# A change to a kernel

A Trainium2 kernel in Tile for eight cores. Each change is traced through the code before it is run; then its result is given, and at the end why.

## The inputs

From the reference program:

~~~python
kernel_name = 'mk_flamingo_gated_d1_seqx_r8_667950'
~~~

The reference program's inputs, by name, type and shape, before any split over the cores:

~~~text
x: bfloat16 [4, 256, 256]
ctx_512: bfloat16 [4, 256, 64]
g_xattn: bfloat16 [1]
g_ffn: bfloat16 [1]
L0_xattn_W_k: bfloat16 [64, 64]
L0_xattn_b_k: bfloat16 [64]
L0_xattn_ln_gamma: bfloat16 [256]
L0_xattn_ln_beta: bfloat16 [256]
L0_ffn_gate_w: bfloat16 [256, 8]
L0_ffn_gate_b: bfloat16 [8]
L0_ffn_w1: bfloat16 [8, 256, 1024]
L0_ffn_b1: bfloat16 [8, 1024]
L0_ffn_w2: bfloat16 [8, 1024, 256]
L0_ffn_b2: bfloat16 [8, 256]
~~~

## The kernel

This version passes the check below.

~~~python
from concourse import bass, mybir
F32 = mybir.dt.float32
BF16 = mybir.dt.bfloat16
ACT = mybir.ActivationFunctionType
ALU = mybir.AluOpType
AX = mybir.AxisListType
NB, S, D, F, E = 4, 256, 256, 1024, 8
LE = 4
P = 128
def input_shard_spec():
    return {
        "x": (("core_a", "core_b"), None, None),
        "ctx_512": (("core_a", "core_b"), None, None),
        "L0_ffn_w1": ("hbm", None, None),
        "L0_ffn_b1": ("hbm", None),
        "L0_ffn_w2": ("hbm", None, None),
        "L0_ffn_b2": ("hbm", None),
    }
def kernel(tc, ins, outs):
    nc = tc.nc
    ins = {k: h[tuple(slice(None) for _ in h.shape)] for k, h in ins.items()}
    x_d, ctx_d = ins["x"], ins["ctx_512"]
    out = outs[0][:, :, :]
    v, a, g, pe = nc.vector, nc.scalar, nc.gpsimd, nc.tensor
    with (
        tc.sbuf_pool(name="const", bufs=1) as cp,
        tc.sbuf_pool(name="work", bufs=2) as wp,
        tc.psum_pool(name="ps", bufs=4) as psa,
        tc.psum_pool(name="po", bufs=4) as pso,
    ):
        x_sb = cp.tile([P, 2, D], BF16, name="x_sb")
        ctx_sb = cp.tile([P, 2, 64], BF16, name="ctx_sb")
        wk_sb = cp.tile([64, 64], BF16, name="wk_sb")
        gam = cp.tile([64, 256], BF16, name="gam")
        bet = cp.tile([P, 256], BF16, name="bet")
        gg = cp.tile([P, 2], BF16, name="gg")
        b1r = cp.tile([32, P], BF16, name="b1r")
        b2r = cp.tile([LE, D], BF16, name="b2r")
        gw = cp.tile([P, 2, E], BF16, name="gw")
        gb = cp.tile([1, E], BF16, name="gb")
        w1 = [cp.tile([P, 2, F], BF16, name=f"w1_{e}") for e in range(LE)]
        w2 = [cp.tile([P, 8, D], BF16, name=f"w2_{e}") for e in range(LE)]
        a.dma_start(out=ctx_sb[:], in_=ctx_d[0].rearrange("(t p) d -> p t d", p=P))
        nc.sync.dma_start(out=x_sb[:, 0, :], in_=x_d[0, 0:P, :])
        nc.sync.dma_start(out=x_sb[:, 1, :], in_=x_d[0, P:S, :])
        a.dma_start(out=wk_sb[:], in_=ins["L0_xattn_W_k"])
        nc.sync.dma_start(out=gam[:], in_=ins["L0_xattn_ln_gamma"].unsqueeze(0).broadcast_to([64, 256]))
        a.dma_start(out=bet[:], in_=ins["L0_xattn_ln_beta"].unsqueeze(0).broadcast_to([P, 256]))
        pid = g.partition_id()
        hb = pid % 2
        gwd = ins["L0_ffn_gate_w"].rearrange("(k p) e -> p k e", p=P)
        gbd = ins["L0_ffn_gate_b"].unsqueeze(0)
        g.dma_start(out=gw[:, :, 0:LE], in_=gwd[:, :, bass.ds(hb * LE, LE)])
        g.dma_start(out=gw[:, :, LE:E], in_=gwd[:, :, bass.ds(LE - hb * LE, LE)])
        g.dma_start(out=gb[:, 0:LE], in_=gbd[:, bass.ds(hb * LE, LE)])
        g.dma_start(out=gb[:, LE:E], in_=gbd[:, bass.ds(LE - hb * LE, LE)])
        g.dma_start(out=gg[:, 0:1], in_=ins["g_xattn"].unsqueeze(0).broadcast_to([P, 1]))
        g.dma_start(out=gg[:, 1:2], in_=ins["g_ffn"].unsqueeze(0).broadcast_to([P, 1]))
        g.dma_start(out=b1r[:], in_=ins["L0_ffn_b1"].rearrange("e (c p) -> (e c) p", p=P))
        g.dma_start(out=b2r[:], in_=ins["L0_ffn_b2"])
        for e in range(LE):
            nc.sync.dma_start(out=w1[e][:], in_=ins["L0_ffn_w1"][e].rearrange("(k p) f -> p k f", p=P))
            nc.sync.dma_start(out=w2[e][:], in_=ins["L0_ffn_w2"][e].rearrange("(c p) d -> p c d", p=P))
        ident = cp.tile([P, P], BF16, name="ident")
        g.memset(ident[:], 0.0)
        g.affine_select(out=ident[:], in_=ident[:], compare_op=ALU.not_equal, fill=1.0,
                        base=0, pattern=[[-1, P]], channel_multiplier=1)
        cen = cp.tile([P, 2, 256], BF16, name="cen")
        g.memset(cen[:], -1.0 / 256)
        for jt in range(2):
            g.affine_select(out=cen[:, jt, :], in_=cen[:, jt, :], compare_op=ALU.not_equal,
                            fill=255.0 / 256, base=jt * P, pattern=[[-1, 256]], channel_multiplier=1)
        ones = cp.tile([1, P], BF16, name="ones")
        v.memset(ones[:], 1.0)
        tg = cp.tile([P, 2], F32, name="tg")
        tg0 = cp.tile([P, 2], F32, name="tg0")
        eps = cp.tile([P, 1], F32, name="eps")
        v.memset(eps[:], 1e-5)
        a.preload_act_table_set("natural_log_exp_and_others")
        a.activation(tg0[:], gg[:], ACT.Exp, scale=2.0)
        v.tensor_scalar(tg0[:], tg0[:], 1.0, None, ALU.add)
        v.reciprocal(tg0[:], tg0[:])
        v.tensor_scalar(tg[:], tg0[:], -2.0, 1.0, ALU.mult, ALU.add)
        ctxc_ps = psa.tile([P, 2, 64], F32, name="ctxc_ps", tag="a")
        for jt in range(2):
            for k in range(2):
                pe.matmul(ctxc_ps[:, jt, :], cen[:, k, jt * P:(jt + 1) * P], ctx_sb[:, k, :], start=k == 0, stop=k == 1)
        ctxc = cp.tile([P, 2, 64], BF16, name="ctxc")
        a.copy(ctxc[:], ctxc_ps[:])
        cT_ps = psa.tile([64, 256], F32, name="cT_ps", tag="a")
        for k in range(2):
            pe.matmul(cT_ps[:], ctx_sb[:, k, :], cen[:, k, :], start=k == 0, stop=k == 1)
        cT = cp.tile([64, 256], BF16, name="cT")
        v.tensor_copy(cT[:], cT_ps[:])
        g_ps = psa.tile([64, 64], F32, name="g_ps", tag="a")
        pe.matmul(g_ps[:], wk_sb[:], wk_sb[:], start=True, stop=True)
        gram = cp.tile([64, 64], BF16, name="gram")
        a.copy(gram[:], g_ps[:])
        t_ps = psa.tile([64, 256], F32, name="t_ps", tag="a")
        pe.matmul(t_ps[:], gram[:], cT[:], start=True, stop=True)
        t2 = cp.tile([64, 2, 256], BF16, name="t2")
        a.copy(t2[:, 0, :], t_ps[:])
        v.tensor_tensor(t2[:, 1, :], t_ps[:], gam[:], ALU.mult)
        b1_ps = psa.tile([P, 32], BF16, name="b1_ps", tag="a")
        pe.transpose(b1_ps[:], b1r[:], ident[:32, :32])
        b1 = cp.tile([P, 32], F32, name="b1")
        a.copy(b1[:], b1_ps[:])
        hT = cp.tile([P, 2, S], BF16, name="hT")
        acc = [cp.tile([P, D], F32, name=f"acc{t}") for t in range(2)]
        comb = [cp.tile([P, E], F32, name=f"comb{t}") for t in range(2)]
        for t in range(2):
            xt = x_sb[:, t, :]
            xT_ps = psa.tile([P, 2, P], BF16, name="xT_ps", tag="a")
            for jt in range(2):
                pe.transpose(xT_ps[:, jt, :], x_sb[:, t, jt * P:(jt + 1) * P], ident[:])
            xT = wp.tile([P, 2, P], BF16, name="xT")
            v.tensor_copy(xT[:], xT_ps[:])
            st = wp.tile([P, 6], F32, name="st")
            mv = wp.tile([P, 2], F32, name="mv")
            v.bn_stats(st[:], xt)
            v.bn_aggr(mv[:], st[:])
            epx = wp.tile([P, 1], F32, name="epx")
            v.tensor_scalar(epx[:], mv[:, 1:2], 1e-5, 256e-6, ALU.add, ALU.mult)
            o_ps = psa.tile([64, P], F32, name="o_ps", tag="a")
            for jt in range(2):
                pe.matmul(o_ps[:], ctxc[:, jt, :], xT[:, jt, :], start=jt == 0, stop=jt == 1)
            oT = wp.tile([64, P], BF16, name="oT")
            a.copy(oT[:], o_ps[:])
            z_ps = pso.tile([P, 2, 256], F32, name="z_ps", tag="o")
            pe.matmul(z_ps[:], oT[:], t2[:], start=True, stop=True)
            sz = wp.tile([P, 6], F32, name="sz")
            mz = wp.tile([P, 2], F32, name="mz")
            v.bn_stats(sz[:], z_ps[:, 0, :])
            v.bn_aggr(mz[:], sz[:])
            rs = wp.tile([P, 1], F32, name="rs")
            a.activation(rs[:], mz[:, 1:2], ACT.Ln, bias=epx[:])
            a.activation(rs[:], rs[:], ACT.Exp, scale=-0.5)
            u = wp.tile([P, 256], F32, name="u")
            v.scalar_tensor_tensor(u[:], z_ps[:, 1, :], rs[:], bet[:], ALU.mult, ALU.add)
            nm = wp.tile([P, 1], F32, name="nm")
            v.tensor_reduce(nm[:], u[:], AX.X, ALU.max, negate=True)
            ex = wp.tile([P, 256], F32, name="ex")
            sm = wp.tile([P, 1], F32, name="sm")
            a.activation(ex[:], u[:], ACT.Exp, bias=nm[:], accum_out=sm[:])
            v.reciprocal(sm[:], sm[:])
            v.tensor_scalar(sm[:], sm[:], tg[:, 0:1], None, ALU.mult)
            x1 = wp.tile([P, 256], F32, name="x1")
            v.scalar_tensor_tensor(x1[:], ex[:], sm[:], xt, ALU.mult, ALU.add)
            s1 = wp.tile([P, 6], F32, name="s1")
            m1 = wp.tile([P, 2], F32, name="m1")
            v.bn_stats(s1[:], x1[:])
            v.bn_aggr(m1[:], s1[:])
            r1 = wp.tile([P, 1], F32, name="r1")
            a.activation(r1[:], m1[:, 1:2], ACT.Ln, bias=eps[:])
            a.activation(r1[:], r1[:], ACT.Exp, scale=-0.5)
            h = wp.tile([P, 256], BF16, name="h")
            v.tensor_scalar(h[:], x1[:], m1[:, 0:1], r1[:], ALU.subtract, ALU.mult)
            hT_ps = psa.tile([P, 2, P], BF16, name="hT_ps", tag="a")
            for k in range(2):
                pe.transpose(hT_ps[:, k, :], h[:, k * P:(k + 1) * P], ident[:])
            v.tensor_copy(hT[:, :, t * P:(t + 1) * P], hT_ps[:])
            l_ps = psa.tile([P, E], F32, name="l_ps", tag="a")
            for k in range(2):
                pe.matmul(l_ps[:], hT[:, k, t * P:(t + 1) * P], gw[:, k, :], start=k == 0, stop=False)
            pe.matmul(l_ps[:], ones[:], gb[:], start=False, stop=True)
            lg = wp.tile([P, E], F32, name="lg")
            v.tensor_copy(lg[:], l_ps[:])
            mx = wp.tile([P, 8], F32, name="mx")
            v.max(mx[:], lg[:])
            nh = wp.tile([P, 1], F32, name="nh")
            v.tensor_scalar(nh[:], mx[:, 0:1], mx[:, 1:2], -0.5, ALU.add, ALU.mult)
            th = wp.tile([P, E], F32, name="th")
            a.activation(th[:], lg[:], ACT.Tanh, bias=nh[:])
            hf = wp.tile([P, 1], F32, name="hf")
            v.tensor_scalar(hf[:], tg[:, 1:2], 0.5, None, ALU.mult)
            v.tensor_scalar(th[:], th[:], 1.0, hf[:], ALU.add, ALU.mult)
            v.scalar_tensor_tensor(comb[t][:], lg[:], mx[:, 1:2], th[:], ALU.is_ge, ALU.mult)
            cb = wp.tile([P, LE], BF16, name="cb")
            v.tensor_copy(cb[:], comb[t][:, 0:LE])
            cb_ps = psa.tile([LE, P], BF16, name="cb_ps", tag="a")
            pe.transpose(cb_ps[:], cb[:], ident[:])
            cbT = wp.tile([LE, P], BF16, name="cbT")
            a.copy(cbT[:], cb_ps[:])
            bb_ps = pso.tile([P, D], F32, name="bb_ps", tag="o")
            pe.matmul(bb_ps[:], cbT[:], b2r[:], start=True, stop=True)
            v.scalar_tensor_tensor(acc[t][:], x1[:], 0.5, bb_ps[:], ALU.mult, ALU.add)
        y = [cp.tile([P, D], BF16, name=f"y{t}") for t in range(2)]
        hid = [cp.tile([P, 8, S], BF16, name=f"hid{e}") for e in range(LE)]
        def up(e):
            for c2 in range(4):
                ph = psa.tile([P, 2, S], F32, name="ph", tag="a")
                for c in range(2):
                    ft = c2 * 2 + c
                    for k in range(2):
                        pe.matmul(ph[:, c, :], w1[e][:, k, ft * P:(ft + 1) * P], hT[:, k, :], start=k == 0, stop=k == 1)
                    a.activation(hid[e][:, ft, :], ph[:, c, :], ACT.Gelu_apprx_tanh, bias=b1[:, e * 8 + ft:e * 8 + ft + 1])
        def down(e):
            for t in range(2):
                po = pso.tile([P, D], F32, name="po", tag="o")
                for ft in range(8):
                    pe.matmul(po[:], hid[e][:, ft, t * P:(t + 1) * P], w2[e][:, ft, :], start=ft == 0, stop=ft == 7)
                dst = acc[t] if e < LE - 1 else y[t]
                v.scalar_tensor_tensor(dst[:], po[:], comb[t][:, e:e + 1], acc[t][:], ALU.mult, ALU.add)
        up(0)
        for e in range(1, LE):
            up(e)
            down(e - 1)
        down(LE - 1)
        every = [cp.tile([P, 8, D], BF16, name=f"every{t}") for t in range(2)]
        fin = [cp.tile([P, 4, D], BF16, name=f"fin{t}") for t in range(2)]
        with tc.collective(replica_groups=[list(range(8))], shared_outs=[every[0][:], every[1][:]], sems=2) as cc:
            for t in range(2):
                cc.remote_dma_broadcast_einops(every[t][:], y[t][:], remote_sem=cc.sems[t], repeat="R p f -> S p R f")
            for t in range(2):
                cc.wait_inc(cc.sems[t], 16, acquire=[every[t][:]])
        for t in range(2):
            ev = every[t][:].rearrange("p (b h) d -> p b h d", h=2)
            v.tensor_tensor(fin[t][:], ev[:, :, 0, :], ev[:, :, 1, :], ALU.add)
            nc.sync.dma_start(out=out[:, t * P:(t + 1) * P, :].rearrange("b p d -> p b d"), in_=fin[t][:])
~~~

## The check

Each version is built for the chip and then run in the instruction-level simulator with its race detector on. The run must end, and the outputs must be finite and agree with the reference within bounds. A version can fail by a data race, a semaphore race, a deadlock, NaN or inf, wrong values, a read of memory that it has not written, or a refusal by the build. The simulator fills memory that was never written with NaN and refuses most reads of bytes that still belong to an earlier tile. Tile gives a tile its slot at its first write; tiles of one tag take their slots in the order in which the code first writes them, while other ready work may be reordered; a deadlock over slots is found when the kernel is built. The race detector takes semaphore waits and drains, with what follows from them, as order. Queue order serves between TensorE's matmuls and transposes, except in the row-tile case below; on another engine it does not order a compute instruction's write after an earlier compute instruction's read, whatever the distance. It also counts as data races, when nothing orders them, two engines on one PSUM bank and 32-partition quadrant, reads included; two matmuls from different row tiles of one tiling mode into one bank and quadrant; and two Pool instructions in which different Q7 cores both read or both write the same 16 partitions, the cores being counted from each operand's start partition. A wait on an engine's compute instruction covers its earlier compute instructions. Most reads of SBUF or PSUM bytes last written under another tensor's name are refused, padding included.

## Change 1, to the kernel above

~~~diff
--- before.py
+++ after.py
@@ -1,9 +1,12 @@
+import ml_dtypes
+import numpy as np
 from concourse import bass, mybir
 F32 = mybir.dt.float32
 BF16 = mybir.dt.bfloat16
 ACT = mybir.ActivationFunctionType
 ALU = mybir.AluOpType
 AX = mybir.AxisListType
+ENG = mybir.EngineType
 NB, S, D, F, E = 4, 256, 256, 1024, 8
 LE = 4
 P = 128
@@ -21,17 +24,21 @@
     ins = {k: h[tuple(slice(None) for _ in h.shape)] for k, h in ins.items()}
     x_d, ctx_d = ins["x"], ins["ctx_512"]
     out = outs[0][:, :, :]
-    v, a, g, pe = nc.vector, nc.scalar, nc.gpsimd, nc.tensor
+    v, a, g, pe, sp = nc.vector, nc.scalar, nc.gpsimd, nc.tensor, nc.sync
+    ident_d = nc.inline_tensor(np.eye(P, dtype=ml_dtypes.bfloat16), name="ident_const")
     with (
         tc.sbuf_pool(name="const", bufs=1) as cp,
         tc.sbuf_pool(name="work", bufs=2) as wp,
         tc.psum_pool(name="ps", bufs=4) as psa,
-        tc.psum_pool(name="po", bufs=4) as pso,
+        tc.psum_pool(name="po", bufs=3) as pso,
+        tc.psum_pool(name="pw", bufs=1) as psw,
+        tc.manual_schedule(engines={ENG.PE, ENG.Activation, ENG.DVE, ENG.SP, ENG.Pool}),
     ):
         x_sb = cp.tile([P, 2, D], BF16, name="x_sb")
         ctx_sb = cp.tile([P, 2, 64], BF16, name="ctx_sb")
         wk_sb = cp.tile([64, 64], BF16, name="wk_sb")
-        gam = cp.tile([64, 256], BF16, name="gam")
+        ident = cp.tile([P, P], BF16, name="ident")
+        gam = cp.tile([P, 256], BF16, name="gam")
         bet = cp.tile([P, 256], BF16, name="bet")
         gg = cp.tile([P, 2], BF16, name="gg")
         b1r = cp.tile([32, P], BF16, name="b1r")
@@ -40,12 +47,16 @@
         gb = cp.tile([1, E], BF16, name="gb")
         w1 = [cp.tile([P, 2, F], BF16, name=f"w1_{e}") for e in range(LE)]
         w2 = [cp.tile([P, 8, D], BF16, name=f"w2_{e}") for e in range(LE)]
-        a.dma_start(out=ctx_sb[:], in_=ctx_d[0].rearrange("(t p) d -> p t d", p=P))
-        nc.sync.dma_start(out=x_sb[:, 0, :], in_=x_d[0, 0:P, :])
-        nc.sync.dma_start(out=x_sb[:, 1, :], in_=x_d[0, P:S, :])
-        a.dma_start(out=wk_sb[:], in_=ins["L0_xattn_W_k"])
-        nc.sync.dma_start(out=gam[:], in_=ins["L0_xattn_ln_gamma"].unsqueeze(0).broadcast_to([64, 256]))
-        a.dma_start(out=bet[:], in_=ins["L0_xattn_ln_beta"].unsqueeze(0).broadcast_to([P, 256]))
+        sp.dma_start(out=ctx_sb[:], in_=ctx_d[0].rearrange("(t p) d -> p t d", p=P))
+        sp.dma_start(out=wk_sb[:], in_=ins["L0_xattn_W_k"])
+        sp.dma_start(out=ident[:], in_=ident_d[:, :])
+        sp.dma_start(out=x_sb[:, 0, :], in_=x_d[0, 0:P, :])
+        sp.dma_start(out=x_sb[:, 1, :], in_=x_d[0, P:S, :])
+        sp.dma_start(out=gam[:], in_=ins["L0_xattn_ln_gamma"].unsqueeze(0).broadcast_to([P, 256]))
+        sp.dma_start(out=bet[:], in_=ins["L0_xattn_ln_beta"].unsqueeze(0).broadcast_to([P, 256]))
+        g.dma_start(out=gg[:, 0:1], in_=ins["g_xattn"].unsqueeze(0).broadcast_to([P, 1]))
+        g.dma_start(out=gg[:, 1:2], in_=ins["g_ffn"].unsqueeze(0).broadcast_to([P, 1]))
+        g.dma_start(out=b1r[:], in_=ins["L0_ffn_b1"].rearrange("e (c p) -> (e c) p", p=P))
         pid = g.partition_id()
         hb = pid % 2
         gwd = ins["L0_ffn_gate_w"].rearrange("(k p) e -> p k e", p=P)
@@ -54,158 +65,199 @@
         g.dma_start(out=gw[:, :, LE:E], in_=gwd[:, :, bass.ds(LE - hb * LE, LE)])
         g.dma_start(out=gb[:, 0:LE], in_=gbd[:, bass.ds(hb * LE, LE)])
         g.dma_start(out=gb[:, LE:E], in_=gbd[:, bass.ds(LE - hb * LE, LE)])
-        g.dma_start(out=gg[:, 0:1], in_=ins["g_xattn"].unsqueeze(0).broadcast_to([P, 1]))
-        g.dma_start(out=gg[:, 1:2], in_=ins["g_ffn"].unsqueeze(0).broadcast_to([P, 1]))
-        g.dma_start(out=b1r[:], in_=ins["L0_ffn_b1"].rearrange("e (c p) -> (e c) p", p=P))
         g.dma_start(out=b2r[:], in_=ins["L0_ffn_b2"])
         for e in range(LE):
-            nc.sync.dma_start(out=w1[e][:], in_=ins["L0_ffn_w1"][e].rearrange("(k p) f -> p k f", p=P))
-            nc.sync.dma_start(out=w2[e][:], in_=ins["L0_ffn_w2"][e].rearrange("(c p) d -> p c d", p=P))
-        ident = cp.tile([P, P], BF16, name="ident")
-        g.memset(ident[:], 0.0)
-        g.affine_select(out=ident[:], in_=ident[:], compare_op=ALU.not_equal, fill=1.0,
-                        base=0, pattern=[[-1, P]], channel_multiplier=1)
-        cen = cp.tile([P, 2, 256], BF16, name="cen")
-        g.memset(cen[:], -1.0 / 256)
-        for jt in range(2):
-            g.affine_select(out=cen[:, jt, :], in_=cen[:, jt, :], compare_op=ALU.not_equal,
-                            fill=255.0 / 256, base=jt * P, pattern=[[-1, 256]], channel_multiplier=1)
+            sp.dma_start(out=w1[e][:], in_=ins["L0_ffn_w1"][e].rearrange("(k p) f -> p k f", p=P))
+            sp.dma_start(out=w2[e][:], in_=ins["L0_ffn_w2"][e].rearrange("(c p) d -> p c d", p=P))
+        a.preload_act_table_set("natural_log_exp_and_others")
+        negj = cp.tile([P, 256], BF16, name="negj")
+        v.memset(negj[:], -1.0 / 256)
         ones = cp.tile([1, P], BF16, name="ones")
         v.memset(ones[:], 1.0)
+        eps = cp.tile([P, 1], F32, name="eps")
+        v.memset(eps[:], 1e-5)
+        warm_ps = psw.tile([P, 256], F32, name="warm_ps")
+        def warm(n):
+            for _ in range(n):
+                pe.matmul(warm_ps[:], negj[:, 0:P], negj[:], start=True, stop=True)
+        warm(8)
+        ctxm_ps = psa.tile([P, 64], F32, name="ctxm_ps", tag="a")
+        for k in range(2):
+            pe.matmul(ctxm_ps[:], negj[:, 0:P], ctx_sb[:, k, :], start=k == 0, stop=k == 1)
+        cT_ps = psa.tile([64, 256], F32, name="cT_ps", tag="a")
+        for k in range(2):
+            pe.matmul(cT_ps[:], ctx_sb[:, k, :], negj[:], start=k == 0, stop=False)
+        g_ps = pso.tile([64, 64], F32, name="g_ps", tag="o")
+        pe.matmul(g_ps[:], wk_sb[:], wk_sb[:], start=True, stop=True)
+        for k in range(2):
+            pe.matmul(cT_ps[:, k * P:(k + 1) * P], ctx_sb[:, k, :], ident[:], start=False, stop=k == 1)
+        ctxc = cp.tile([P, 2, 64], BF16, name="ctxc")
+        v.tensor_tensor(ctxc[:], ctx_sb[:], ctxm_ps[:].unsqueeze(1).broadcast_to([P, 2, 64]), ALU.add)
+        gram = cp.tile([64, 64], BF16, name="gram")
+        a.copy(gram[:], g_ps[:])
+        cT = cp.tile([64, 256], BF16, name="cT")
+        v.tensor_copy(cT[:], cT_ps[:])
+        xT_ps, xT, o_ps, oT, z_ps = [], [], [], [], []
+        for t in range(2):
+            xT_ps.append(psa.tile([P, 2, P], BF16, name=f"xT_ps{t}", tag="a"))
+            xT.append(cp.tile([P, 2, P], BF16, name=f"xT{t}"))
+            oT.append(cp.tile([64, P], BF16, name=f"oT{t}"))
+        mv = cp.tile([P, 2, 2], F32, name="mv")
+        st = cp.tile([P, 2, 6], F32, name="st")
+        epx = cp.tile([P, 2], F32, name="epx")
+        def x_transposes(t):
+            for jt in range(2):
+                pe.transpose(xT_ps[t][:, jt, :], x_sb[:, t, jt * P:(jt + 1) * P], ident[:])
+        def x_stats(t):
+            v.bn_stats(st[:, t, :], x_sb[:, t, :])
+            v.bn_aggr(mv[:, t, :], st[:, t, :])
+            v.tensor_scalar(epx[:, t:t + 1], mv[:, t, 1:2], 1e-5, 256e-6, ALU.add, ALU.mult)
+        def o_mm(t):
+            o_ps.append(psa.tile([64, P], F32, name=f"o_ps{t}", tag="a"))
+            for jt in range(2):
+                pe.matmul(o_ps[t][:], ctxc[:, jt, :], xT[t][:, jt, :], start=jt == 0, stop=jt == 1)
+        t_ps = pso.tile([64, 256], F32, name="t_ps", tag="o")
+        t2 = cp.tile([64, 2, 256], BF16, name="t2")
+        x_transposes(0)
+        pe.matmul(t_ps[:], gram[:], cT[:], start=True, stop=True)
+        a.copy(xT[0][:], xT_ps[0][:])
+        x_transposes(1)
+        v.bn_stats(st[:, 0, :], x_sb[:, 0, :])
+        v.tensor_tensor(t2[:, 1, :], t_ps[:], gam[0:64, :], ALU.mult)
+        a.copy(t2[:, 0, :], t_ps[:])
+        o_mm(0)
+        v.tensor_copy(oT[0][:], o_ps[0][:])
+        a.copy(xT[1][:], xT_ps[1][:])
+        o_mm(1)
+        v.bn_aggr(mv[:, 0, :], st[:, 0, :])
+        v.tensor_scalar(epx[:, 0:1], mv[:, 0, 1:2], 1e-5, 256e-6, ALU.add, ALU.mult)
+        for t in range(2):
+            z_ps.append(pso.tile([P, 2, 256], F32, name=f"z_ps{t}", tag="o"))
+            pe.matmul(z_ps[t][:], oT[t][:], t2[:], start=True, stop=True)
+        v.tensor_copy(oT[1][:], o_ps[1][:])
+        x_stats(1)
+        b1_ps = psa.tile([P, 32], BF16, name="b1_ps", tag="a")
+        pe.transpose(b1_ps[:], b1r[:], ident[:32, :32])
+        b1 = cp.tile([P, 32], F32, name="b1")
+        warm(30)
+        def col(name):
+            return [cp.tile([P, 1], F32, name=f"{name}{t}") for t in range(2)]
+        def wide(name, dt=F32):
+            return [cp.tile([P, 256], dt, name=f"{name}{t}") for t in range(2)]
+        sz, rs, nmx, sm, s1, r1 = (col(n) for n in ("sz", "rs", "nmx", "sm", "s1", "r1"))
+        u, ex, x1, h = wide("u"), wide("ex"), wide("x1"), wide("h", BF16)
+        junk = cp.tile([P, 256], F32, name="junk")
         tg = cp.tile([P, 2], F32, name="tg")
         tg0 = cp.tile([P, 2], F32, name="tg0")
-        eps = cp.tile([P, 1], F32, name="eps")
-        v.memset(eps[:], 1e-5)
-        a.preload_act_table_set("natural_log_exp_and_others")
+        tgn = cp.tile([P, 1], F32, name="tgn")
+        nm1 = cp.tile([P, 2], F32, name="nm1")
+        for t in range(2):
+            a.activation(junk[:], z_ps[t][:, 0, :], ACT.Square, accum_out=sz[t][:])
+            a.activation(rs[t][:], sz[t][:], ACT.Ln, scale=1.0 / 256, bias=epx[:, t:t + 1])
+            a.activation(rs[t][:], rs[t][:], ACT.Exp, scale=-0.5)
         a.activation(tg0[:], gg[:], ACT.Exp, scale=2.0)
+        a.copy(b1[:], b1_ps[:])
+        for t in range(2):
+            v.scalar_tensor_tensor(u[t][:], z_ps[t][:, 1, :], rs[t][:], bet[:], ALU.mult, ALU.add)
+            v.tensor_reduce(nmx[t][:], u[t][:], AX.X, ALU.max, negate=True)
+            a.activation(ex[t][:], u[t][:], ACT.Exp, bias=nmx[t][:], accum_out=sm[t][:])
         v.tensor_scalar(tg0[:], tg0[:], 1.0, None, ALU.add)
         v.reciprocal(tg0[:], tg0[:])
         v.tensor_scalar(tg[:], tg0[:], -2.0, 1.0, ALU.mult, ALU.add)
-        ctxc_ps = psa.tile([P, 2, 64], F32, name="ctxc_ps", tag="a")
-        for jt in range(2):
+        v.tensor_scalar(tgn[:], tg[:, 0:1], 1.0 / 256, None, ALU.mult)
+        v.tensor_scalar(nm1[:], mv[:, :, 0], tgn[:], -1.0, ALU.add, ALU.mult)
+        for t in range(2):
+            v.reciprocal(sm[t][:], sm[t][:])
+            v.tensor_scalar(sm[t][:], sm[t][:], tg[:, 0:1], None, ALU.mult)
+            v.scalar_tensor_tensor(x1[t][:], ex[t][:], sm[t][:], x_sb[:, t, :], ALU.mult, ALU.add)
+            a.activation(junk[:], x1[t][:], ACT.Square, bias=nm1[:, t:t + 1], accum_out=s1[t][:])
+            a.activation(r1[t][:], s1[t][:], ACT.Ln, scale=1.0 / 256, bias=eps[:])
+            a.activation(r1[t][:], r1[t][:], ACT.Exp, scale=-0.5)
+        a.preload_act_table_set("gelu_apprx_tanh_and_others")
+        hT = cp.tile([P, 2, S], BF16, name="hT")
+        def h_tile(t):
+            v.tensor_scalar(h[t][:], x1[t][:], nm1[:, t:t + 1], r1[t][:], ALU.add, ALU.mult)
+            hT_ps = pso.tile([P, 2, P], BF16, name=f"hT_ps{t}", tag="o")
             for k in range(2):
-                pe.matmul(ctxc_ps[:, jt, :], cen[:, k, jt * P:(jt + 1) * P], ctx_sb[:, k, :], start=k == 0, stop=k == 1)
-        ctxc = cp.tile([P, 2, 64], BF16, name="ctxc")
-        a.copy(ctxc[:], ctxc_ps[:])
-        cT_ps = psa.tile([64, 256], F32, name="cT_ps", tag="a")
-        for k in range(2):
-            pe.matmul(cT_ps[:], ctx_sb[:, k, :], cen[:, k, :], start=k == 0, stop=k == 1)
-        cT = cp.tile([64, 256], BF16, name="cT")
-        v.tensor_copy(cT[:], cT_ps[:])
-        g_ps = psa.tile([64, 64], F32, name="g_ps", tag="a")
-        pe.matmul(g_ps[:], wk_sb[:], wk_sb[:], start=True, stop=True)
-        gram = cp.tile([64, 64], BF16, name="gram")
-        a.copy(gram[:], g_ps[:])
-        t_ps = psa.tile([64, 256], F32, name="t_ps", tag="a")
-        pe.matmul(t_ps[:], gram[:], cT[:], start=True, stop=True)
-        t2 = cp.tile([64, 2, 256], BF16, name="t2")
-        a.copy(t2[:, 0, :], t_ps[:])
-        v.tensor_tensor(t2[:, 1, :], t_ps[:], gam[:], ALU.mult)
-        b1_ps = psa.tile([P, 32], BF16, name="b1_ps", tag="a")
-        pe.transpose(b1_ps[:], b1r[:], ident[:32, :32])
-        b1 = cp.tile([P, 32], F32, name="b1")
-        a.copy(b1[:], b1_ps[:])
-        hT = cp.tile([P, 2, S], BF16, name="hT")
-        acc = [cp.tile([P, D], F32, name=f"acc{t}") for t in range(2)]
-        comb = [cp.tile([P, E], F32, name=f"comb{t}") for t in range(2)]
-        for t in range(2):
-            xt = x_sb[:, t, :]
-            xT_ps = psa.tile([P, 2, P], BF16, name="xT_ps", tag="a")
-            for jt in range(2):
-                pe.transpose(xT_ps[:, jt, :], x_sb[:, t, jt * P:(jt + 1) * P], ident[:])
-            xT = wp.tile([P, 2, P], BF16, name="xT")
-            v.tensor_copy(xT[:], xT_ps[:])
-            st = wp.tile([P, 6], F32, name="st")
-            mv = wp.tile([P, 2], F32, name="mv")
-            v.bn_stats(st[:], xt)
-            v.bn_aggr(mv[:], st[:])
-            epx = wp.tile([P, 1], F32, name="epx")
-            v.tensor_scalar(epx[:], mv[:, 1:2], 1e-5, 256e-6, ALU.add, ALU.mult)
-            o_ps = psa.tile([64, P], F32, name="o_ps", tag="a")
-            for jt in range(2):
-                pe.matmul(o_ps[:], ctxc[:, jt, :], xT[:, jt, :], start=jt == 0, stop=jt == 1)
-            oT = wp.tile([64, P], BF16, name="oT")
-            a.copy(oT[:], o_ps[:])
-            z_ps = pso.tile([P, 2, 256], F32, name="z_ps", tag="o")
-            pe.matmul(z_ps[:], oT[:], t2[:], start=True, stop=True)
-            sz = wp.tile([P, 6], F32, name="sz")
-            mz = wp.tile([P, 2], F32, name="mz")
-            v.bn_stats(sz[:], z_ps[:, 0, :])
-            v.bn_aggr(mz[:], sz[:])
-            rs = wp.tile([P, 1], F32, name="rs")
-            a.activation(rs[:], mz[:, 1:2], ACT.Ln, bias=epx[:])
-            a.activation(rs[:], rs[:], ACT.Exp, scale=-0.5)
-            u = wp.tile([P, 256], F32, name="u")
-            v.scalar_tensor_tensor(u[:], z_ps[:, 1, :], rs[:], bet[:], ALU.mult, ALU.add)
-            nm = wp.tile([P, 1], F32, name="nm")
-            v.tensor_reduce(nm[:], u[:], AX.X, ALU.max, negate=True)
-            ex = wp.tile([P, 256], F32, name="ex")
-            sm = wp.tile([P, 1], F32, name="sm")
-            a.activation(ex[:], u[:], ACT.Exp, bias=nm[:], accum_out=sm[:])
-            v.reciprocal(sm[:], sm[:])
-            v.tensor_scalar(sm[:], sm[:], tg[:, 0:1], None, ALU.mult)
-            x1 = wp.tile([P, 256], F32, name="x1")
-            v.scalar_tensor_tensor(x1[:], ex[:], sm[:], xt, ALU.mult, ALU.add)
-            s1 = wp.tile([P, 6], F32, name="s1")
-            m1 = wp.tile([P, 2], F32, name="m1")
-            v.bn_stats(s1[:], x1[:])
-            v.bn_aggr(m1[:], s1[:])
-            r1 = wp.tile([P, 1], F32, name="r1")
-            a.activation(r1[:], m1[:, 1:2], ACT.Ln, bias=eps[:])
-            a.activation(r1[:], r1[:], ACT.Exp, scale=-0.5)
-            h = wp.tile([P, 256], BF16, name="h")
-            v.tensor_scalar(h[:], x1[:], m1[:, 0:1], r1[:], ALU.subtract, ALU.mult)
-            hT_ps = psa.tile([P, 2, P], BF16, name="hT_ps", tag="a")
+                pe.transpose(hT_ps[:, k, :], h[t][:, k * P:(k + 1) * P], ident[:])
+            v.tensor_copy(hT[:, :, t * P:(t + 1) * P], hT_ps[:])
+        acc = wide("acc")
+        y = wide("y", BF16)
+        hid = [cp.tile([P, 8, S], BF16, name=f"hid{e}") for e in range(LE)]
+        def up_mm(ph, e, ft, t0, n):
             for k in range(2):
-                pe.transpose(hT_ps[:, k, :], h[:, k * P:(k + 1) * P], ident[:])
-            v.tensor_copy(hT[:, :, t * P:(t + 1) * P], hT_ps[:])
-            l_ps = psa.tile([P, E], F32, name="l_ps", tag="a")
-            for k in range(2):
-                pe.matmul(l_ps[:], hT[:, k, t * P:(t + 1) * P], gw[:, k, :], start=k == 0, stop=False)
-            pe.matmul(l_ps[:], ones[:], gb[:], start=False, stop=True)
-            lg = wp.tile([P, E], F32, name="lg")
-            v.tensor_copy(lg[:], l_ps[:])
-            mx = wp.tile([P, 8], F32, name="mx")
-            v.max(mx[:], lg[:])
-            nh = wp.tile([P, 1], F32, name="nh")
-            v.tensor_scalar(nh[:], mx[:, 0:1], mx[:, 1:2], -0.5, ALU.add, ALU.mult)
-            th = wp.tile([P, E], F32, name="th")
-            a.activation(th[:], lg[:], ACT.Tanh, bias=nh[:])
-            hf = wp.tile([P, 1], F32, name="hf")
-            v.tensor_scalar(hf[:], tg[:, 1:2], 0.5, None, ALU.mult)
-            v.tensor_scalar(th[:], th[:], 1.0, hf[:], ALU.add, ALU.mult)
-            v.scalar_tensor_tensor(comb[t][:], lg[:], mx[:, 1:2], th[:], ALU.is_ge, ALU.mult)
-            cb = wp.tile([P, LE], BF16, name="cb")
-            v.tensor_copy(cb[:], comb[t][:, 0:LE])
-            cb_ps = psa.tile([LE, P], BF16, name="cb_ps", tag="a")
-            pe.transpose(cb_ps[:], cb[:], ident[:])
-            cbT = wp.tile([LE, P], BF16, name="cbT")
-            a.copy(cbT[:], cb_ps[:])
-            bb_ps = pso.tile([P, D], F32, name="bb_ps", tag="o")
-            pe.matmul(bb_ps[:], cbT[:], b2r[:], start=True, stop=True)
-            v.scalar_tensor_tensor(acc[t][:], x1[:], 0.5, bb_ps[:], ALU.mult, ALU.add)
-        y = [cp.tile([P, D], BF16, name=f"y{t}") for t in range(2)]
-        hid = [cp.tile([P, 8, S], BF16, name=f"hid{e}") for e in range(LE)]
-        def up(e):
+                pe.matmul(ph, w1[e][:, k, ft * P:(ft + 1) * P], hT[:, k, t0:t0 + n], start=k == 0, stop=k == 1)
+        def gelu(e, ft, ph):
+            a.activation(hid[e][:, ft, :], ph, ACT.Gelu_apprx_tanh, bias=b1[:, e * 8 + ft:e * 8 + ft + 1])
+        def up(e, between=None):
             for c2 in range(4):
                 ph = psa.tile([P, 2, S], F32, name="ph", tag="a")
                 for c in range(2):
                     ft = c2 * 2 + c
+                    up_mm(ph[:, c, :], e, ft, 0, S)
+                    gelu(e, ft, ph[:, c, :])
+                if between is not None and c2 == 1:
+                    between()
+        def down(e, t):
+            po = pso.tile([P, D], F32, name="po", tag="o")
+            for ft in range(8):
+                pe.matmul(po[:], hid[e][:, ft, t * P:(t + 1) * P], w2[e][:, ft, :], start=ft == 0, stop=ft == 7)
+            dst = acc[t] if e < LE - 1 else y[t]
+            v.scalar_tensor_tensor(dst[:], po[:], comb[:, t, e:e + 1], acc[t][:], ALU.mult, ALU.add)
+        h_tile(0)
+        ph0 = [psa.tile([P, 2, S], F32, name="ph", tag="a") for _ in range(4)]
+        for ft in range(8):
+            up_mm(ph0[ft // 2][:, ft % 2, 0:P], 0, ft, 0, P)
+        h_tile(1)
+        l_ps = pso.tile([P, 2, E], F32, name="l_ps", tag="o")
+        for ft in range(8):
+            up_mm(ph0[ft // 2][:, ft % 2, P:S], 0, ft, P, P)
+            if ft == 1:
+                for t in range(2):
                     for k in range(2):
-                        pe.matmul(ph[:, c, :], w1[e][:, k, ft * P:(ft + 1) * P], hT[:, k, :], start=k == 0, stop=k == 1)
-                    a.activation(hid[e][:, ft, :], ph[:, c, :], ACT.Gelu_apprx_tanh, bias=b1[:, e * 8 + ft:e * 8 + ft + 1])
-        def down(e):
+                        pe.matmul(l_ps[:, t, :], hT[:, k, t * P:(t + 1) * P], gw[:, k, :], start=k == 0, stop=False)
+                    pe.matmul(l_ps[:, t, :], ones[:], gb[:], start=False, stop=True)
+        mx = cp.tile([P, 2, 8], F32, name="mx")
+        hs = cp.tile([P, 2], F32, name="hs")
+        th = cp.tile([P, 2, E], F32, name="th")
+        ge = cp.tile([P, 2, E], F32, name="ge")
+        comb = cp.tile([P, 2, E], F32, name="comb")
+        hf = cp.tile([P, 1], F32, name="hf")
+        cb = cp.tile([P, 2, LE], BF16, name="cb")
+        cbT = cp.tile([LE, 2, P], BF16, name="cbT")
+        v.tensor_scalar(hf[:], tg[:, 1:2], 0.5, None, ALU.mult)
+        for t in range(2):
+            v.max(mx[:, t, :], l_ps[:, t, :])
+        v.tensor_tensor(hs[:], mx[:, :, 0], mx[:, :, 1], ALU.add)
+        v.scalar_tensor_tensor(th[:], hs[:].unsqueeze(2).broadcast_to([P, 2, E]), -0.5, l_ps[:], ALU.mult, ALU.add)
+        v.tensor_tensor(ge[:], l_ps[:], mx[:, :, 1:2].broadcast_to([P, 2, E]), ALU.is_ge)
+        for ft in range(4):
+            gelu(0, ft, ph0[ft // 2][:, ft % 2, :])
+        a.activation(th[:], th[:], ACT.Tanh)
+        for ft in range(4, 8):
+            gelu(0, ft, ph0[ft // 2][:, ft % 2, :])
+        v.tensor_scalar(th[:], th[:], 1.0, hf[:], ALU.add, ALU.mult)
+        v.tensor_tensor(comb[:], th[:], ge[:], ALU.mult)
+        v.tensor_copy(cb[:], comb[:, :, 0:LE])
+        def gate_t():
+            cb_ps = pso.tile([LE, 2, P], BF16, name="cb_ps", tag="o")
             for t in range(2):
-                po = pso.tile([P, D], F32, name="po", tag="o")
-                for ft in range(8):
-                    pe.matmul(po[:], hid[e][:, ft, t * P:(t + 1) * P], w2[e][:, ft, :], start=ft == 0, stop=ft == 7)
-                dst = acc[t] if e < LE - 1 else y[t]
-                v.scalar_tensor_tensor(dst[:], po[:], comb[t][:, e:e + 1], acc[t][:], ALU.mult, ALU.add)
-        up(0)
-        for e in range(1, LE):
-            up(e)
-            down(e - 1)
-        down(LE - 1)
+                pe.transpose(cb_ps[:, t, :], cb[:, t, :], ident[:])
+            v.tensor_copy(cbT[:], cb_ps[:])
+        up(1, gate_t)
+        for t in range(2):
+            bb_ps = pso.tile([P, D], F32, name="bb_ps", tag="o")
+            pe.matmul(bb_ps[:], cbT[:, t, :], b2r[:], start=True, stop=True)
+            v.scalar_tensor_tensor(acc[t][:], x1[t][:], 0.5, bb_ps[:], ALU.mult, ALU.add)
+        down(0, 0)
+        down(0, 1)
+        up(2)
+        down(1, 0)
+        up(3)
+        down(1, 1)
+        for t in range(2):
+            down(2, t)
+            down(3, t)
         every = [cp.tile([P, 8, D], BF16, name=f"every{t}") for t in range(2)]
         fin = [cp.tile([P, 4, D], BF16, name=f"fin{t}") for t in range(2)]
         with tc.collective(replica_groups=[list(range(8))], shared_outs=[every[0][:], every[1][:]], sems=2) as cc:
@@ -216,4 +268,4 @@
         for t in range(2):
             ev = every[t][:].rearrange("p (b h) d -> p b h d", h=2)
             v.tensor_tensor(fin[t][:], ev[:, :, 0, :], ev[:, :, 1, :], ALU.add)
-            nc.sync.dma_start(out=out[:, t * P:(t + 1) * P, :].rearrange("b p d -> p b d"), in_=fin[t][:])
+            sp.dma_start(out=out[:, t * P:(t + 1) * P, :].rearrange("b p d -> p b d"), in_=fin[t][:])
~~~

### Trace

1. Hunks in order.
- Imports and `ENG`: numpy, ml_dtypes and an engine enum.
- Setup: `ident_d` is an inline DRAM constant. Pool `po` drops from 4 to 3 buffers, `pw` adds 1, and `tc.manual_schedule` names five engines.
- Tiles: `ident` moves up, and `gam` grows to `[P, 256]`.
- Loads: plain ones go to `sp`; `gg` and `b1r` come earlier on `g`; the `ident` and `cen` construction is removed.
- Front: `negj`, `warm_ps`, and new routes to `ctxc` and `cT`. Both token tiles are interleaved by hand, with lists `xT`, `o_ps`, `oT`, `z_ps`.
- Middle: sums of squares through `accum_out` replace bn_stats on `z_ps` and `x1`; `nm1` holds the negated mean.
- Gate and FFN: expert 0 is split into token halves in four `ph` tiles; the gate is batched in `l_ps`, `th`, `ge`, `comb`, `cb`, `cbT`; `down(e, t)` is reordered.
- Tail: the output DMA names `sp`.

2. PSUM space. `ps` 4 + `po` 3 + `pw` 1 = 8 banks. The largest tile is `ph`, 2 × 256 × 4 = 2048 bytes, one bank. The Trainium skill gives 8 banks of 2 KiB per partition, so this fits exactly. SBUF stays far below its limit: weights 32 KiB and `hid` 16 KiB per partition, with smaller tiles besides.

3. Does the new centring keep its meaning? `negj` is -1/256 throughout, exact in bf16. `ctxm_ps` is the negated mean over 2 × 128 tokens, and `ctxc` adds it to `ctx_sb`. `cT_ps` takes the mean over all 256 columns with `start=k == 0`, then `ctx_sb[:, k, :]` through `ident` into columns k·128 to k·128+127 with `start=False`. The has-written bits of those columns are already set, so these add. `g_ps` between them is in another pool's bank, so its start does not clear them. `stop=False` on columns 0–127 leaves the values intact, since on a chip last_mm changes nothing. The values equal the old centred ones.

4. Operand legality at the front. `v.tensor_tensor(ctxc[:], ctx_sb[:], ctxm_ps...)` has one PSUM input. `v.tensor_tensor(t2[:, 1, :], t_ps[:], gam[0:64, :], ...)` also has one. DVE and ACT both read `t_ps`, but within one tensor Tile orders a same-bank pair of engines.

5. Tag "a", first writes: `ctxm_ps`, `cT_ps`, `xT_ps0`, `xT_ps1`, `o_ps0`, `o_ps1`, `b1_ps`, four `ph0`, then the `ph` tiles of `up`. `o_ps0` follows the release of `ctxm_ps` by the `ctxc` add, and `o_ps1` follows the `cT` copy. `b1_ps` follows `a.copy(xT[0][:], xT_ps[0][:])`. The last `ph0` needs `a.copy(b1[:], b1_ps[:])`, which precedes the softmax on ACT. No cycle appears.

6. Tag "o", three slots: `g_ps`, `t_ps`, `z_ps0`, `z_ps1`, `hT_ps0`, `hT_ps1`, `l_ps`, `cb_ps`, two `bb_ps`, then `po`. `z_ps1` takes the slot of `g_ps` after the `gram` copy; `hT_ps0` follows the `t_ps` readers; `hT_ps1` follows `u[0]`; `l_ps` follows `u[1]`. Every releasing reader stands earlier in the code than the new first write.

7. Who writes each of the new list tiles before its first read? `xT[0]`: `a.copy(xT[0][:], xT_ps[0][:])` precedes `o_mm(0)`. `xT[1]`: its copy precedes `o_mm(1)`. `oT[0]`: `v.tensor_copy(oT[0][:], o_ps[0][:])` stands directly after `o_mm(0)` and before the z loop. These three are in order.

8. `oT[1]` remains. The z loop is `for t in range(2):` with `pe.matmul(z_ps[t][:], oT[t][:], t2[:], start=True, stop=True)`. Trip t=0 reads `oT[0]`, which is written. Trip t=1 reads `oT[1]`. The only write of that tile is `v.tensor_copy(oT[1][:], o_ps[1][:])`, and it stands after the loop.

9. Could an earlier line fill `oT[1]`? The first loop only calls `oT.append(cp.tile([64, P], BF16, name=f"oT{t}"))`, which creates tiles without writing them. The names `oT0` and `oT1` differ, so the copy to `oT[0]` writes other bytes. Nothing else in the diff names `oT`.

10. Could the dependency tracker turn the later copy into a producer? It records accesses in trace order: the matmul is a read with no earlier writer, and the later DVE copy can only become a write after that read. Manual scheduling keeps the written order only within each engine, so it does not bring the copy ahead either. So the matmul for t=1 consumes a `[64, 128]` operand that no instruction has written. A tile gets its slot at its first write, so at this read it has no slot either. Were it allowed through, 64 partitions of NaN would enter `z_ps1`, then `sz1`, `u1`, `x1[1]` and the outputs of the second token tile.

11. Remaining places. The identity mean(x1) = mean(x) + tg/256 holds because softmax sums to one, and `nm1` negates it. The `z_ps` variance as a plain mean square holds since `cT` is centred over tokens. Each `ph0` start clears the bank's bits but not its data, and each two-matmul group ends before the next begins. In `l_ps` the t=0 group ends before t=1 starts. `th` is lg − (m0+m1)/2, as before. `gate_t` waits on `cb`, whose Tanh precedes the ACT work of `up(1)`, so no cycle arises. `down(3, t)` follows `down(2, t)` on the same `acc[t]`.

12. Weighing. The only fault found is certain on every schedule: the second z matmul reads `oT[1]` ahead of its sole writer. The expected first sign is a refused read of never-written memory. NaN would be its downstream form, and a build complaint about an unallocated tile is a lesser possibility that the printed lines do not settle.

Verdict before the run: it reads memory that it has not written, or goes out of bounds (chance of passing: 3 in 100).

### Result

The version read memory that it had not written, or went out of bounds.

~~~text
concourse.bass_interp.WorkerFailure: Worker process crashed during simulation: 1 (exit code 1), 2 (exit code 1), 3 (exit code 1), 4 (exit code 1), 5 (exit code 1), 6 (exit code 1), 7 (exit code 1), 8 (exit code 1)
Worker 1 raised RuntimeError: Attempt to read data for sbuf tensor oT1_192 (id: 34) accessed memory that's uninitialized
(The other workers' errors are in this exception's `raised`, and on stderr.)
~~~

## Trying a fix

Step 8 found this fault: the refused sbuf tensor `oT1_192` in the message is its `oT[1]`, and the quoted Worker 1 is one of eight that crashed. The copy must precede the z loop yet follow `o_mm(1)`, its source; just before the loop satisfies both.

~~~diff
--- before.py
+++ after.py
@@ -132,8 +132,8 @@
         v.bn_aggr(mv[:, 0, :], st[:, 0, :])
         v.tensor_scalar(epx[:, 0:1], mv[:, 0, 1:2], 1e-5, 256e-6, ALU.add, ALU.mult)
+        v.tensor_copy(oT[1][:], o_ps[1][:])
         for t in range(2):
             z_ps.append(pso.tile([P, 2, 256], F32, name=f"z_ps{t}", tag="o"))
             pe.matmul(z_ps[t][:], oT[t][:], t2[:], start=True, stop=True)
-        v.tensor_copy(oT[1][:], o_ps[1][:])
         x_stats(1)
         b1_ps = psa.tile([P, 32], BF16, name="b1_ps", tag="a")
~~~

The t=1 matmul now has an earlier writer of `oT[1]` to wait for. The copy waits only for `o_mm(1)`, which needs no z result, so no cycle forms, and no tile or bank is added. PSUM stays at 8 banks. What remains is a fault that the early stop hid, in the gate, the split expert 0 or the tail under manual scheduling; a reading of those lines finds none, so passing is likely. Chance of passing: 88 in 100.

The patched version passed the check.

The run confirms that the failing version had no other fault the check can see; the patched version was not run on a chip. The patch cures the fault and gives up nothing of the change. "The copy must precede the z loop" is too strong: it need only precede the t=1 matmul, so splitting the loop would also serve. "Waits only for `o_mm(1)`" omits the vector work queued ahead, the `epx` line included.

## Why change 1 failed

The rule comes from the message together with the order of lines in the code: a tile must be written, in program order, before a matmul reads it. A dependency is taken from accesses in the order in which the code makes them, so a copy traced after the matmul can only be ordered as a write after that read. Before the change, each trip copied `oT` directly above its own z matmul. A chip would be harmed too: by the code, the second token tile would be computed from whatever those 64 partitions held (not run).

The trace in hindsight. The forecast was right. Step 8 decided it, by running trip t=1 and finding the sole write of `oT[1]` below the loop; step 9 ruled out another writer, though its "Nothing else in the diff names `oT`" is not literally true: the line that makes the empty lists and the removed lines name it too, and none of them writes `oT[1]`. Step 10's claim that the read has no slot stays open: the message gives a named tensor and uninitialized memory, not a missing address. The first result settles step 12's doubt between a refused read, NaN and a build complaint, and the pass of the patched version bears out that step's finding of a single fault.

To carry over. When a hand-interleaved schedule puts per-tile work in a loop, run every trip and check that the write of each list element it reads stands above that read.
